# A change to a kernel

A Trainium2 kernel in raw Bass. Each change is traced through the code before it is run; then its result is given, and at the end why.

## The inputs

The reference program's inputs, by name, type and shape:

~~~text
x: float32 [6250, 256]
src: int32 [100000]
dst: int32 [100000]
edge_attr_12: float32 [100000, 12]
edge_attr_16: float32 [100000, 16]
edge_type_7: int32 [100000]
edge_type_8: int32 [100000]
edge_weight: float32 [100000]
L0_gnn_Ws1: float32 [256, 256]
L0_gnn_Wd1: float32 [256, 256]
L0_gnn_as1: float32 [8, 32]
L0_gnn_ad1: float32 [8, 32]
L0_gnn_We1: float32 [16, 256]
L0_gnn_ae1: float32 [8, 32]
L0_gnn_te1: float32 [7, 256]
L0_gnn_Wo1: float32 [256, 256]
L0_gnn_bo1: float32 [256]
L0_gnn_b1: float32 [256]
L0_gnn_lg1: float32 [256]
L0_gnn_lb1: float32 [256]
L0_gnn_Ws2: float32 [256, 256]
L0_gnn_Wd2: float32 [256, 256]
L0_gnn_as2: float32 [8, 32]
L0_gnn_ad2: float32 [8, 32]
L0_gnn_We2: float32 [16, 256]
L0_gnn_ae2: float32 [8, 32]
L0_gnn_te2: float32 [7, 256]
L0_gnn_Wo2: float32 [256, 256]
L0_gnn_bo2: float32 [256]
L0_gnn_b2: float32 [256]
L0_gnn_lg2: float32 [256]
L0_gnn_lb2: float32 [256]
L0_gnn_bng1: float32 [256]
L0_gnn_bnb1: float32 [256]
L0_gnn_bng2: float32 [256]
L0_gnn_bnb2: float32 [256]
L1_gnn_W_node_to_message: float32 [64, 256]
L1_gnn_W_radial_to_message: float32 [64, 12]
L1_gnn_W_lin1: float32 [64, 64]
L1_gnn_W_lin2: float32 [64, 64]
L1_gnn_b_lin2: float32 [64]
L1_gnn_W_message_to_node: float32 [256, 64]
L2_gnn_weight: float32 [8, 256, 256]
L2_gnn_sl_w: float32 [256, 256]
L2_gnn_sl_b: float32 [256]
L3_gnn_W: float32 [256, 256]
L3_gnn_a1: float32 [256, 1]
L3_gnn_a2: float32 [256, 1]
~~~

## The kernel

This version passes the check below. Parts that the changes do not touch are left out, as marked.

~~~python
from contextlib import ExitStack
import numpy as np
import concourse.bass as bass
from concourse import mybir
F32 = mybir.dt.float32
I32 = mybir.dt.int32
BF16 = mybir.dt.bfloat16
ALU = mybir.AluOpType
ACT = mybir.ActivationFunctionType
AX_X = mybir.AxisListType.X
P = 128
N_NODES = 6250
N_EDGES = 100000
D = 256
# ... lines 15 to 21 left out
FILT = 64
NEG_SLOPE = 0.2
EPS = 1e-5
# ... lines 25 to 27 left out
NT = -(-N_NODES // NPT)
# ... lines 29 to 37 left out
SETS = 4
# ... lines 39 to 42 left out
SCH = -(-S // P)
# ... lines 44 to 52 left out
CT = 5
NCK = NT // CT
assert NT % CT == 0 and NCK % 2 == 0
NORM_STEPS = 2 * CT + 1
CHUNK_ORDER = [(True, 0)] + [x for t in range(1, CT) for x in ((True, t), (False, t - 1))] + [(False, CT - 1)]
PAIR_ORDER = [(True, 0)] + [x for t in range(1, 2 * CT) for x in ((True, t), (False, t - 1))] + [(False, 2 * CT - 1)]
K_ACC = 2
RING = 12
# ... lines 61 to 66 left out
class Chain:
    def __init__(self, eng, sem, per=0):
        self.eng, self.sem, self.per = eng, sem, per
        self.base, self.k = 0, 0
    def turn(self, n):
        self.base, self.k = n * self.per, 0
    def do(self, ins):
        ins.then_inc(self.sem, 1)
        self.k += 1
    def wait(self):
        self.eng.wait_ge(self.sem, self.base + self.k)
    def link(self, ins):
        self.do(ins)
        self.wait()
    def close(self):
        assert self.k == self.per, (self.k, self.per)
def buf_maker(nc, ctx, prefix):
    def sb(name, shape, dt=F32):
        return ctx.enter_context(nc.sbuf_tensor(f"{prefix}_{name}", shape, dt))
# ... lines 86 to 88 left out
def phase_constants(nc, m, sem):
    ready = sem("iota_ready")
    step = sem("const_step")
    with ExitStack() as ctx:
        sb, _ = buf_maker(nc, ctx, "const")
# ... lines 94 to 97 left out
            def _(pool):
                nc.gpsimd.iota(iota_i[:], pattern=[[1, S]], base=0, channel_multiplier=0).then_inc(ready, 1)
                nc.gpsimd.iota(pidx_i[:], pattern=[[1, 1]], base=0, channel_multiplier=1).then_inc(ready, 1)
# ... lines 101 to 116 left out
def phase_index(nc, m, d, sem):
    loaded = sem("edges_loaded")
    tiles_ready = sem("edge_rows_ready")
    step = sem("index_step")
    moved = sem("slot_moved")
    taken = sem("slot_taken")
# ... lines 123 to 125 left out
    stored = sem("carried_stored")
# ... lines 127 to 129 left out
        sb, ps = buf_maker(nc, ctx, "ix")
# ... lines 131 to 154 left out
            def _(sp):
                flat = d.dst_ext.rearrange("t p -> (t p)")
                for name, at in (("dst", P), ("dprev", P - 1)):
                    sp.dma_start(raw[name][:], flat[at:at + TP * P].rearrange("(c t p) -> t c p", c=TCH, p=P)).then_inc(loaded, 16)
                sp.dma_start(raw["src"][:], d.src.rearrange("(c t) p -> t c p", c=TCH)).then_inc(loaded, 16)
                sp.dma_start(raw["rel"][:], d.type8.rearrange("(c t) p -> t c p", c=TCH)).then_inc(loaded, 16)
                sp.dma_start(rows[:, 3, :, :], d.weight.rearrange("(c t) p -> t c p", c=TCH)).then_inc(loaded, 16)
                with nc.allow_non_contiguous_dma(reason="one word per edge tile"):
                    sp.dma_start(dnext_raw[:], d.dst_ext[2:2 + TP, 0:1].rearrange("(c t) p -> t (c p)", c=TCH)).then_inc(loaded, 16)
# ... lines 164 to 292 left out
def phase_edge_weights(nc, m, d, w, sem):
    loaded = sem("weights_loaded")
    zeroed = sem("zeroed")
    step = sem("ew_step")
# ... lines 297 to 299 left out
        sb, ps = buf_maker(nc, ctx, "ew")
# ... lines 301 to 307 left out
            def _(sp):
                sp.wait_ge(zeroed, 1)
                for l in range(2):
                    sp.dma_start(wt[0:EDIM, l, :], w[f"We{l + 1}"]).then_inc(loaded, 16)
                    sp.dma_start(wt[32:39, l, :], w[f"te{l + 1}"]).then_inc(loaded, 16)
                    sp.dma_start(ae[:, l, :], w[f"ae{l + 1}"].rearrange("h (o c) -> o (h c)", o=1).to_broadcast([39, D])).then_inc(loaded, 16)
# ... lines 314 to 330 left out
            def _(pe):
                pe.wait_ge(folded, 1)
                nc.tensor.matmul(psum[:], pick[:], m.fold[:, 0:2 * H], start=True, stop=True).then_inc(self_ready, 1)
def phase_terms_rows(nc, m, d, sem):
# ... lines 335 to 345 left out
    stored = sem("terms_stored")
    zeroed = sem("attr_zeroed")
    x_ready = [sem(f"x_loaded{b}") for b in range(2)]
    t_ready = sem("x_turned")
# ... lines 350 to 356 left out
        sb, ps = buf_maker(nc, ctx, "et")
# ... lines 358 to 360 left out
        turn = [sb(f"turn{h}", [P, HALF * Q]) for h in range(2)]
# ... lines 362 to 486 left out
def phase_table_weights(nc, m, w, l, sem):
    loaded = sem("weights_loaded")
    step = sem("tw_step")
    with ExitStack() as ctx:
        sb, ps = buf_maker(nc, ctx, f"tw{l}")
        wd = sb("wd", [P, 2, D])
        av = sb("av", [P, 2, D])
        prod = sb("prod", [P, 2, 2, D])
        with nc.Block() as block:
            @block.sync
            def _(sp):
                sp.dma_start(m.w_table[:, :, 0:D], w[f"Ws{l}"].rearrange("(k p) n -> p k n", p=P)).then_inc(loaded, 16)
                sp.dma_start(wd[:], w[f"Wd{l}"].rearrange("(k p) n -> p k n", p=P)).then_inc(loaded, 16)
                sp.dma_start(av[:, 0, :], w[f"ad{l}"].rearrange("h (o c) -> o (h c)", o=1).to_broadcast([P, D])).then_inc(loaded, 16)
                sp.dma_start(av[:, 1, :], w[f"as{l}"].rearrange("h (o c) -> o (h c)", o=1).to_broadcast([P, D])).then_inc(loaded, 16)
            @block.vector
            def _(dve):
                ch = Chain(dve, step)
                dve.wait_ge(loaded, 4 * 16)
                for k in range(2):
                    ch.do(nc.vector.tensor_tensor(prod[:, k, 0, :], m.w_table[:, k, 0:D], av[:, 0, :], ALU.mult))
                    ch.do(nc.vector.tensor_tensor(prod[:, k, 1, :], wd[:, k, :], av[:, 1, :], ALU.mult))
                ch.wait()
                for k in range(2):
                    ch.do(nc.vector.tensor_reduce(m.w_table[:, k, D:D + 2 * H], prod[:, k, :, :].rearrange("p a (h c) -> p (a h) c", c=C), AX_X, ALU.add))
                ch.wait()
# ... lines 513 to 525 left out
def phase_attention(nc, m, d, l, sem):
    x_ready = [sem(f"rows_gathered{b}") for b in range(SETS)]
# ... lines 528 to 542 left out
    shift_ready = sem("shifted")
# ... lines 544 to 548 left out
    acc_done = sem("added")
# ... lines 550 to 555 left out
    with ExitStack() as ctx:
        sb, ps = buf_maker(nc, ctx, f"at{l}")
# ... lines 558 to 570 left out
        shifted = sb("shifted", [P, GROUP, H])
# ... lines 572 to 859 left out
def phase_places(nc, m, d, sem):
    turned = sem("places_turned")
    copied = sem("places_copied")
    stored = sem("places_stored")
    with ExitStack() as ctx:
        sb, ps = buf_maker(nc, ctx, "pl")
# ... lines 866 to 873 left out
            def _(pe):
                for c in range(SCH):
                    n = P if c < FULL else REST
                    nc.tensor.matmul(psum[c // 4][0:n, c % 4, :], m.loc[:, c * P:c * P + n], m.ident[:], start=True, stop=True)
                    ins = nc.tensor.matmul(psF[c // 4][0:n, c % 4, :], m.first[:, c * P:c * P + n], m.ident[:], start=True, stop=True)
                ins.then_inc(turned, 1)
            @block.vector
            def _(dve):
                dve.wait_ge(turned, 1)
                nc.vector.tensor_copy(rows[:, 0:4, :], psum[0][:])
                nc.vector.tensor_copy(rows[:, 4:FULL, :], psum[1][:, 0:FULL - 4, :])
                nc.vector.tensor_copy(rows[0:REST, FULL, :], psum[1][0:REST, FULL - 4, :])
                nc.vector.tensor_scalar(flags[:, 0:4, :], psF[0][:], -BIG, None, ALU.mult)
                nc.vector.tensor_scalar(flags[:, 4:FULL, :], psF[1][:, 0:FULL - 4, :], -BIG, None, ALU.mult)
                nc.vector.tensor_scalar(flags[0:REST, FULL, :], psF[1][0:REST, FULL - 4, :], -BIG, None, ALU.mult).then_inc(copied, 1)
            @block.sync
            def _(sp):
                sp.wait_ge(copied, 1)
                sp.dma_start(d.places[0:FULL * P, :].rearrange("(c p) e -> p c e", p=P), rows[:, 0:FULL, :]).then_inc(stored, 16)
                sp.dma_start(d.places[FULL * P:S + 2 * GROUP, :], rows[0:REST, FULL, :]).then_inc(stored, 16)
                for h in range(H):
                    sp.dma_start(d.flags[0:FULL * P, h, :].rearrange("(c p) e -> p c e", p=P), flags[:, 0:FULL, :]).then_inc(stored, 16)
                    sp.dma_start(d.flags[FULL * P:S + 2 * GROUP, h, :], flags[0:REST, FULL, :]).then_inc(stored, 16)
                sp.wait_ge(stored, 32 + 32 * H)
def phase_carry(nc, m, d, l, cagg, sem):
    zeroed = sem("tail_zeroed")
    loaded = sem("carry_loaded")
    step = sem("carry_step")
# ... lines 902 to 912 left out
    with ExitStack() as ctx:
        sb, ps = buf_maker(nc, ctx, f"cy{l}")
# ... lines 915 to 926 left out
        with nc.Block() as block:
            @block.sync
            def _(sp):
                sp.wait_ge(zeroed, 1)
                sp.dma_start(rows[:, 0:FULL, :], d.carry[0:FULL * P, :].rearrange("(c p) k -> p c k", p=P)).then_inc(loaded, 16)
                if S % P:
                    sp.dma_start(rows[0:S % P, FULL, :], d.carry[FULL * P:S, :]).then_inc(loaded, 16)
            @block.tensor
            def _(pe):
# ... lines 936 to 946 left out
                for g in range(KS // GROUP):
                    pe.load(regs, m.step_chunk[0:1, g * GROUP:(g + 1) * GROUP])
                    cs = [pe.snap(r, min_val=0, max_val=SCH - 1) for r in regs]
# ... lines 950 to 955 left out
            def _(act):
                act.wait_ge(diff_ready, 1)
                nc.scalar.activation(ex[:], diff[:], ACT.Exp).then_inc(ex_ready, 1)
# ... lines 959 to 1004 left out
def phase_factors(nc, m, d, l, cagg, fac, sem):
    step = sem("factor_step")
# ... lines 1007 to 1009 left out
        sb, ps = buf_maker(nc, ctx, f"fa{l}")
# ... lines 1011 to 1045 left out
            def _(act):
                act.wait_ge(diff_ready, 1)
                nc.scalar.activation(fac[:].rearrange("p a n h -> p (a n h)"), mm[:].rearrange("p a n h -> p (a n h)"), ACT.Exp).then_inc(ex_ready, 1)
def phase_project_norm(nc, m, d, w, l, h_dram, cagg, fac, bn, sem):
# ... lines 1050 to 1052 left out
    x_ready = [sem(f"xs_loaded{b}") for b in range(2)]
    h_ready = [sem(f"h_loaded{b}") for b in range(2)]
    carried = sem("carried_weighed")
    shifted = sem("h_shifted")
    step = sem("weigh_step")
    sum_ready = sem("weighed")
    t_ready = sem("turned")
# ... lines 1060 to 1062 left out
    st_step = sem("stats_step")
    eps_ready = sem("var_eps")
    sd_ready = sem("deviation")
    rs_step = sem("factor_step")
    rs_ready = sem("normal_factors")
# ... lines 1068 to 1075 left out
    with ExitStack() as ctx:
        sb, ps = buf_maker(nc, ctx, f"pj{l}")
        wo = sb("wo", [P, 2, D])
        bias = sb("bias", [1, 2, D])
# ... lines 1080 to 1086 left out
        st = sb("st", [P, CT, 6])
        mv = sb("mv", [P, NT, 2])
        rs = sb("rs", [P, 2, NT])
        shift = sb("shift", [P, NT])
# ... lines 1091 to 1100 left out
        with nc.Block() as block:
# ... lines 1102 to 1145 left out
            def _(dve):
# ... lines 1147 to 1149 left out
                rch = Chain(dve, rs_step)
                ych = Chain(dve, y_step)
                bch = Chain(dve, bn_step)
                def weigh(c):
                    b = c % 2
                    cs = slice(c * CT, (c + 1) * CT)
# ... lines 1156 to 1172 left out
                def factors(c):
                    cs = slice(c * CT, (c + 1) * CT)
                    dve.wait_ge(sd_ready, c + 1)
                    rch.link(v.reciprocal(rs[:, 1, cs], rs[:, 1, cs]))
                    v.scalar_tensor_tensor(out=shift[:, cs], in0=mv[:, cs, 0], scalar=-1.0, in1=rs[:, 1, cs], op0=ALU.mult, op1=ALU.mult).then_inc(rs_ready, 1)
                def finish(c):
                    y = agg[:, c * CT:(c + 1) * CT, 0:D]
                    dve.wait_ge(n_ready, c * CT + CT)
                    dve.wait_ge(par_ready, 64)
                    ych.link(v.tensor_tensor(y, y, par[:, 0, :].unsqueeze(1).to_broadcast([P, CT, D]), ALU.mult))
                    dve.wait_ge(shifted, c + 1)
                    v.tensor_tensor(y, y, h[c % 2][:], ALU.add).then_inc(y_ready, 1)
# ... lines 1185 to 1210 left out
                def turn(n):
                    q = n % 2
                    if n >= 2:
                        pe.wait_ge(t_copied, n - 1)
                    for k in range(2):
                        ins = nc.tensor.transpose(psT[q][:, k, :], s1[n // CT % 2][:, n % CT, k * P:(k + 1) * P], m.ident[:])
                    ins.then_inc(t_ready, 1)
# ... lines 1218 to 1284 left out
def phase_rows(nc, m, d, kind, bn, weights, table, width, sem):
# ... lines 1286 to 1288 left out
    step = sem("apply_step")
    y_done = sem("rows_ready")
    y_stored = [sem(f"rows_stored{b}") for b in range(2)]
    t_ready = sem("turned")
# ... lines 1293 to 1295 left out
    stored = [sem(f"table_stored{b}") for b in range(2)]
    eps_ready = sem("var_eps")
    sd_ready = sem("deviation")
    held = sem("held")
    PER = NORM_STEPS + 4 if kind == "x1" else 2
    with ExitStack() as ctx:
        sb, ps = buf_maker(nc, ctx, f"rw{kind}")
# ... lines 1303 to 1306 left out
        st = sb("st", [P, CT, 6])
        mv = sb("mv", [P, CT, 2])
        sd = sb("sd", [P, 2, CT])
# ... lines 1310 to 1411 left out
def phase_conv_weights(nc, m, w, sem):
    loaded = sem("weights_loaded")
    ready = sem("joined")
    step = sem("copied")
    with ExitStack() as ctx:
        sb, ps = buf_maker(nc, ctx, "cw")
# ... lines 1418 to 1427 left out
            def _(sp):
                sp.dma_start(wn[:], w["c_W_node_to_message"]).then_inc(loaded, 16)
                sp.dma_start(l1T[:], w["c_W_lin1_T"]).then_inc(loaded, 16)
                sp.dma_start(l2[:], w["c_W_lin2"]).then_inc(loaded, 16)
                sp.dma_start(b2[:], w["c_b_lin2"].rearrange("(k o) -> k o", o=1)).then_inc(loaded, 16)
                sp.dma_start(wmT[:], w["c_W_message_to_node_T"]).then_inc(loaded, 16)
                sp.dma_start(m.w_radial[:], w["c_W_radial_to_message_T"]).then_inc(loaded, 16)
            @block.tensor
            def _(pe):
                pe.wait_ge(loaded, 6 * 16)
                for k in range(2):
                    nc.tensor.matmul(psI[:, k, :], wn[:, k * P:(k + 1) * P], l1T[:], start=True, stop=True)
                nc.tensor.matmul(psB[:], b2[:], wmT[:], start=True, stop=True)
                nc.tensor.matmul(psO[:], l2[:], wmT[:], start=True, stop=True).then_inc(ready, 1)
            @block.vector
            def _(dve):
                ch = Chain(dve, step)
                dve.wait_ge(ready, 1)
                ch.do(nc.vector.tensor_copy(m.w_conv_in[:], psI[:]))
                ch.do(nc.vector.tensor_copy(m.w_conv_out[:], psO[:]))
                ch.do(nc.vector.tensor_copy(m.b_conv_out[:], psB[:]))
                dve.wait_ge(loaded, 6 * 16)
                ch.wait()
def phase_cutoff(nc, m, d, sem):
    step = sem("cut_step")
# ... lines 1453 to 1456 left out
    turn = 2.0 * np.pi
    with ExitStack() as ctx:
        sb, _ = buf_maker(nc, ctx, "cut")
# ... lines 1460 to 1464 left out
            def _(sp):
                sp.dma_start(m.w_tile[:], d.w_tile).then_inc(w_loaded, 16)
                sp.dma_start(m.src_tile[:], d.src_tile).then_inc(rows_loaded, 16)
                sp.dma_start(m.rel_tile[:], d.rel_tile).then_inc(rows_loaded, 16)
                sp.wait_ge(rows_loaded, 32)
# ... lines 1470 to 1485 left out
            def _(act):
                act.wait_ge(arg_ready, 1)
                nc.scalar.activation(r[:], u[:], ACT.Sin).then_inc(sin_ready, 1)
# ... lines 1489 to 1496 left out
def phase_conv_messages(nc, m, d, sem):
    K = FILT + 1
    SETS_X = RING // 2
    x_ready = [sem(f"rows_gathered{b}") for b in range(SETS_X)]
# ... lines 1501 to 1508 left out
    acc_done = sem("added")
    zeroed = sem("zeroed")
    iota_ready = sem("iota_ready")
    with ExitStack() as ctx:
        sb, ps = buf_maker(nc, ctx, "conv")
# ... lines 1514 to 1517 left out
        prod = sb("prod", [P, GROUP, FILT])
# ... lines 1519 to 1522 left out
        with nc.Block() as block:
# ... lines 1524 to 1539 left out
            def _(sp):
                def load_attr(g, r, turn):
                    sp.wait_ge(f_ready, g + 1)
                    sp.dma_start(attr[r % 2][:], d.attr12_T[:, bass.ds(g * (GROUP * P), GROUP * P)]).then_inc(attr_ready[r % 2], 16)
                tile_turns(sp, load_attr, 0)
# ... lines 1545 to 1579 left out
            def _(act):
                def index(g, r, turn):
                    b = r % SETS_X
                    if not (isinstance(g, int) and g < SETS_X):
                        per = 2 * turn - 1 if r < SETS_X else 2 * turn
                        act.wait_ge(x_ready[b], per * (16 * GROUP) + 16 * GROUP)
                    nc.scalar.copy(idx[b][:], m.src_tile[:, bass.ds(g * GROUP, GROUP)]).then_inc(idx_ready, 1)
                tile_turns(act, index, 1)
            @block.vector
            def _(dve):
# ... lines 1590 to 1602 left out
                def messages(g, r, per):
# ... lines 1604 to 1610 left out
                    nc.vector.tensor_tensor(to[:, :, 0:FILT], prod[:], m.cut[:, at].unsqueeze(2).to_broadcast([P, GROUP, FILT]), ALU.mult).then_inc(msg_ready, 1)
# ... lines 1612 to 1640 left out
def phase_rel_messages(nc, m, d, x, sem):
# ... lines 1642 to 1645 left out
    x_ready = [sem(f"rows_gathered{b}") for b in range(RING)]
# ... lines 1647 to 1650 left out
    acc_done = sem("added")
# ... lines 1652 to 1654 left out
    with ExitStack() as ctx:
        sb, ps = buf_maker(nc, ctx, "rel")
# ... lines 1657 to 1660 left out
        with nc.Block() as block:
            @block.gpsimd
            def _(pool):
                def gather(g, r, turn):
# ... lines 1665 to 1668 left out
                    for j in range(GROUP):
                        at = (r * GROUP + j) * D
                        pool.indirect_dma_start(x[:, at:at + D], None, d.rel_table[:, :],
                                                bass.IndirectOffsetOnAxis(ap=idx[r][:, j:j + 1], axis=0)).then_inc(x_ready[r], 16)
# ... lines 1673 to 1675 left out
            def _(sp):
                with sp.Fori(0, NT + 1) as it:
                    sp.wait_ge(hot_ready, it * 2 + 1)
                    for k in range(K_ACC):
                        sp.dma_start(d.acc[k][bass.ds(it * P, P), :], m.zeros[:]).then_inc(acc_zeroed, 16)
                sp.wait_ge(acc_zeroed, 16 * K_ACC * (NT + 1))
            @block.tensor
            def _(pe):
# ... lines 1684 to 1697 left out
                with pe.Fori(0, NG // RING - 1) as it:
                    for r in range(RING):
                        pe.wait_ge(x_ready[r], it * (16 * GROUP) + 16 * GROUP)
                        sums(it * RING + r, r)
                for g in range(NG - NG % RING - RING, NG):
                    if g < NTG:
                        pe.wait_ge(x_ready[g % RING], g // RING * (16 * GROUP) + 16 * GROUP)
# ... lines 1705 to 1707 left out
            def _(act):
                def index(g, r, turn):
                    if not (isinstance(g, int) and g < RING):
                        act.wait_ge(x_ready[r], turn * (16 * GROUP))
                    nc.scalar.copy(idx[r][:], m.rel_tile[:, bass.ds(g * GROUP, GROUP)]).then_inc(idx_ready, 1)
                tile_turns(act, index, 1)
            @block.vector
            def _(dve):
# ... lines 1716 to 1721 left out
                def onehots(g, b):
                    at = bass.ds(g * GROUP, GROUP)
                    nc.vector.tensor_tensor(hot[b][:], psI[:].unsqueeze(1).to_broadcast([P, GROUP, P]),
                                            m.loc[:, at].unsqueeze(2).to_broadcast([P, GROUP, P]), ALU.is_equal).then_inc(hot_ready, 1)
# ... lines 1726 to 1744 left out
def chunk_of(dram, c):
    return dram[bass.ds(c * CT, CT), :, :].rearrange("t p k -> p t k")
def norm_chunk(v, dve, ch, y, st, mv, sd, eps_ready, sd_ready, done, held, c):
    for t in range(CT):
        ch.do(v.bn_stats(st[:, t, :], y[:, t, :]))
    ch.wait()
    dve.sem_inc(held, 1)
    for t in range(CT):
        ch.do(v.bn_aggr(mv[:, t, :], st[:, t, :]))
    ch.wait()
    v.tensor_scalar(sd[:, 0, :], mv[:, :, 1], EPS, None, ALU.add).then_inc(eps_ready, 1)
    dve.wait_ge(sd_ready, c + 1)
    ch.link(v.reciprocal(sd[:, 1, :], sd[:, 1, :]))
    for t in range(CT):
        ins = v.tensor_scalar(y[:, t, :], y[:, t, :], mv[:, t, 0:1], sd[:, 1, t:t + 1], ALU.subtract, ALU.mult)
    ins.then_inc(done, 1)
def phase_conv_rel(nc, m, d, w, sem):
# ... lines 1762 to 1766 left out
    co_ready = sem("out_ready")
    taken = sem("out_taken")
    y_done = sem("y_done")
    step = sem("norm_step")
    eps_ready = sem("var_eps")
    sd_ready = sem("deviation")
    held = sem("held")
    t_ready = sem("hT_ready")
# ... lines 1775 to 1779 left out
    stored = [sem(f"rows_stored{b}") for b in range(2)]
# ... lines 1781 to 1783 left out
    with ExitStack() as ctx:
        sb, ps = buf_maker(nc, ctx, "cr")
# ... lines 1786 to 1792 left out
        st = sb("st", [P, CT, 6])
        mv = sb("mv", [P, CT, 2])
        sd = sb("sd", [P, 2, CT])
# ... lines 1796 to 1803 left out
        def chunks(eng, body):
            with eng.Fori(0, NCK // 2 - 1) as it:
# ... lines 1806 to 1815 left out
        with nc.Block() as block:
            @block.sync
            def _(sp):
                for b in range(2):
                    sp.dma_start(x[b][:], chunk_of(d.h, b)).then_inc(x_in[b], 16)
# ... lines 1821 to 1824 left out
                for b in range(2):
                    sp.sem_inc(stored[b], 16)
                    sp.sem_inc(base_stored[b], 16)
                def chunk(c, b, turn):
                    if not (isinstance(c, int) and c >= NCK - 2):
                        sp.wait_ge(y_done, c + 1)
                        sp.dma_start(x[b][:], chunk_of(d.h, c + 2)).then_inc(x_in[b], 16)
                    for t in range(CT):
# ... lines 1833 to 1838 left out
                        sp.dma_start(d.rel_table.rearrange("(r n) k -> n r k", r=N_REL)[bass.ds(n * P, P), :, :], rows[q][:]).then_inc(stored[q], 16)
                chunks(sp, chunk)
                for b in range(2):
                    sp.wait_ge(stored[b], 16 * (NT // 2 + 1))
                    sp.wait_ge(base_stored[b], 16 * (NT // 2 + 1))
            @block.tensor
            def _(pe):
# ... lines 1846 to 1850 left out
                def conv_out(n, q):
                    pe.wait_ge(ct_copied, n + 1)
                    if not (isinstance(n, int) and n == 0):
                        pe.wait_ge(taken, n)
                    nc.tensor.matmul(psCO[:], m.ones[0:1, :], m.b_conv_out[:], start=True, stop=False)
                    nc.tensor.matmul(psCO[:], aT[q][:], m.w_conv_out[:], start=False, stop=True).then_inc(co_ready, 1)
                def turn(n, yb, t):
                    if not (isinstance(n, int) and n == 0):
                        pe.wait_ge(t_copied, n)
                    for k in range(2):
                        ins = nc.tensor.transpose(psT[:, k, :], y[yb][:, t, k * P:(k + 1) * P], m.ident[:])
                    ins.then_inc(t_ready, 1)
# ... lines 1863 to 1872 left out
                pe.wait_ge(y_done, 1)
                turn(0, 0, 0)
                def chunk(c, b, it):
                    for t in range(CT):
# ... lines 1877 to 1899 left out
                        if t == CT - 1 and more(c):
                            pe.wait_ge(y_done, c + 2)
# ... lines 1902 to 1904 left out
            def _(act):
# ... lines 1906 to 1915 left out
                def root(c):
                    act.wait_ge(eps_ready, c + 1)
                    nc.scalar.activation(sd[:, 1, :], sd[:, 0, :], ACT.Sqrt).then_inc(sd_ready, 1)
                def turned(n, q):
                    act.wait_ge(t_ready, n + 1)
# ... lines 1921 to 1932 left out
                def chunk(c, b, it):
                    for t in range(CT):
# ... lines 1935 to 1946 left out
                        act.wait_ge(stored[q], use_of(b, t, it) * 16 + 16)
# ... lines 1948 to 1959 left out
            def _(dve):
                v = nc.vector
                ch = Chain(dve, step, NORM_STEPS)
                v.tensor_scalar(m.deg[:].unsqueeze(2), m.sums[:].rearrange("p (n k) -> p n k", k=FILT + 1)[:, :, FILT:FILT + 1], 1.0, None, ALU.max)
                dve.sem_inc(o_copied[0], 2)
                def conv_add(n, yb, t, turn):
# ... lines 1966 to 1968 left out
                    v.tensor_tensor(y[yb][:, t, :], psCO[:], x[yb][:, t, :], ALU.add).then_inc(taken, 1)
                def norm(c, yb):
                    ch.turn(c)
                    dve.wait_ge(taken, c * CT + CT)
                    norm_chunk(v, dve, ch, y[yb], st, mv, sd, eps_ready, sd_ready, y_done, held, c)
                    ch.close()
                for t in range(CT):
                    conv_add(t, 0, t, 0)
                norm(0, 0)
                dve.wait_ge(y_done, 1)
                def chunk(c, b, it):
                    for t in range(CT):
# ... lines 1981 to 1987 left out
                        dve.wait_ge(stored[q], use_of(b, t, it) * 16 + 16)
# ... lines 1989 to 1996 left out
                        if t == CT - 2 and more(c):
                            dve.wait_ge(t_ready, n + 2)
                            norm(c + 1, 1 - b)
                chunks(dve, chunk)
                dve.wait_ge(o_copied[0], 2 * NT + 2)
def phase_gate(nc, m, d, w, sem):
# ... lines 2003 to 2005 left out
    step = sem("norm_step")
    in_ready = [sem(f"base_loaded{b}") for b in range(2)]
    added = sem("base_added")
    y_done = sem("x3_ready")
    stored = [sem(f"x3_stored{b}") for b in range(2)]
    eps_ready = sem("var_eps")
    sd_ready = sem("deviation")
    held = sem("held")
    t_ready = sem("x3T_ready")
# ... lines 2015 to 2018 left out
    with ExitStack() as ctx:
        sb, ps = buf_maker(nc, ctx, "ga")
# ... lines 2021 to 2026 left out
        st = sb("st", [P, CT, 6])
        mv = sb("mv", [P, CT, 2])
        sd = sb("sd", [P, 2, CT])
# ... lines 2030 to 2035 left out
        with nc.Block() as block:
            @block.sync
            def _(sp):
                sp.dma_start(wsup[:, :, 0:D], w["s_W"].rearrange("(k p) n -> p k n", p=P)).then_inc(w_ready, 16)
                sp.dma_start(a2[:], w["s_a2"].rearrange("k o -> o k").to_broadcast([P, D])).then_inc(w_ready, 16)
                with sp.Fori(0, NCK // 2) as it:
                    for b in range(2):
                        c = it * 2 + b
                        sp.wait_ge(added, c + 1)
                        sp.dma_start(base[b][:], chunk_of(d.base, c)).then_inc(in_ready[b], 16)
            @block.gpsimd
            def _(pool):
                with pool.Fori(0, NCK // 2) as it:
                    for b in range(2):
                        c = it * 2 + b
                        pool.wait_ge(y_done, c + 1)
                        pool.sem_inc(held, 1)
                        pool.dma_start(chunk_of(d.h, c), y[b][:]).then_inc(stored[b], 16)
                for b in range(2):
                    pool.wait_ge(stored[b], 16 * (NCK // 2))
            @block.tensor
            def _(pe):
                pe.wait_ge(ws_ready, 1)
                pe.sem_inc(t_ready, 2 * CT)
                pe.sem_inc(o_ready, 2)
                with pe.Fori(0, NCK // 2) as it:
                    for b in range(2):
                        c = it * 2 + b
                        pe.wait_ge(y_done, c + 1)
                        for turned, t in CHUNK_ORDER:
                            q = (b * CT + t) % 2
                            n = c * CT + t
                            if turned:
# ... lines 2069 to 2071 left out
                                ins.then_inc(t_ready, 1)
# ... lines 2073 to 2079 left out
            def _(act):
                act.sem_inc(t_copied, 2)
                act.sem_inc(o_copied, 2)
                with act.Fori(0, NCK // 2) as it:
                    for b in range(2):
                        c = it * 2 + b
                        act.wait_ge(eps_ready, c + 1)
                        nc.scalar.activation(sd[:, 1, :], sd[:, 0, :], ACT.Sqrt).then_inc(sd_ready, 1)
                        for turned, t in CHUNK_ORDER:
                            q = (b * CT + t) % 2
                            n = c * CT + t
                            if turned:
                                act.wait_ge(t_ready, n + 1 + 2 * CT)
# ... lines 2093 to 2098 left out
                nc.scalar.activation(gate[:].unsqueeze(2), gated[:, :, D:D + 1], ACT.Sigmoid).then_inc(gate_ready, 1)
            @block.vector
            def _(dve):
                v = nc.vector
                wch = Chain(dve, wstep)
                dve.sem_inc(added, 2)
                dve.wait_ge(w_ready, 32)
                wch.link(v.tensor_tensor(wa[:], wsup[:, :, 0:D], a2[:].unsqueeze(1).to_broadcast([P, 2, D]), ALU.mult))
                v.tensor_reduce(wsup[:, :, D:D + 1], wa[:], AX_X, ALU.add).then_inc(ws_ready, 1)
                ch = Chain(dve, step, NORM_STEPS + 2)
                def chunk(c, b, turn, reused):
                    ch.turn(c)
                    cs = bass.ds(c * CT, CT)
                    if reused:
                        dve.wait_ge(stored[b], turn * 16)
                    dve.wait_ge(t_ready, c * CT + CT)
                    ch.link(v.reciprocal(deg[:], m.deg[:, cs]))
                    ch.link(v.tensor_tensor(y[b][:], sums[:, cs, 0:D], deg[:].unsqueeze(2).to_broadcast([P, CT, D]), ALU.mult))
                    dve.wait_ge(in_ready[b], turn * 16 + 16)
                    v.tensor_tensor(y[b][:], y[b][:], base[b][:], ALU.add).then_inc(added, 1)
                    dve.wait_ge(added, c + 3)
                    norm_chunk(v, dve, ch, y[b], st, mv, sd, eps_ready, sd_ready, y_done, held, c)
                    ch.close()
                for b in range(2):
                    chunk(b, b, 0, False)
                with dve.Fori(1, NCK // 2) as it:
# ... lines 2125 to 2127 left out
                for t in range(0, NT, NT // 2):
                    ts = slice(t, t + NT // 2)
                    wch.do(v.tensor_tensor(gated[:, ts, 0:D], gated[:, ts, 0:D], gate[:, ts].unsqueeze(2).to_broadcast([P, NT // 2, D]), ALU.mult))
                wch.do(v.tensor_copy(gated[:, :, D:D + 1], gate[:].unsqueeze(2)))
                wch.wait()
def phase_scatter(nc, m, d, sem):
    K = D + 1
    HALF = GROUP // 2
    step = sem("prepare_step")
# ... lines 2137 to 2149 left out
    done = [sem(f"scattered{k}") for k in range(K_ACC)]
    NTURN = NG // SETS
    PER = 2
    with ExitStack() as ctx:
        sb, ps = buf_maker(nc, ctx, "sc")
# ... lines 2155 to 2167 left out
        rows = [sb(f"rows{b}", [P, GROUP, K]) for b in range(2)]
# ... lines 2169 to 2171 left out
        with nc.Block() as block:
            @block.gpsimd
            def _(pool):
                def scatter(g, b, first):
                    pool.wait_ge(idx_ready, g + 1)
                    for j in range(GROUP):
                        i = g * GROUP + j
                        k = j % K_ACC
                        pool.wait_ge(r_copied, i + 1)
                        if not (first and j < K_ACC):
                            pool.wait_ge(done[k], (g * (GROUP // K_ACC) + j // K_ACC) * 16)
                        pool.sem_inc(passed, 1)
                        pool.indirect_dma_start(d.acc[k][0:NR + P, :], bass.IndirectOffsetOnAxis(ap=idx[b][:, j:j + 1], axis=0),
# ... lines 2185 to 2187 left out
                with pool.Fori(1, NTURN) as it:
                    for b in range(SETS):
                        scatter(it * SETS + b, b, False)
                for k in range(K_ACC):
                    pool.wait_ge(done[k], 16 * (S // K_ACC))
            @block.tensor
            def _(pe):
# ... lines 2195 to 2211 left out
                def row(g, b, j, ns):
# ... lines 2213 to 2216 left out
                    nc.tensor.matmul(psR[j % 4][:, 0:K], pick[b % 2][:, j, :], m.gated[:, bass.ds(ns[j] * K, K)], start=True, stop=True).then_inc(r_ready, 1)
# ... lines 2218 to 2220 left out
                with pe.Fori(0, NTURN) as it:
# ... lines 2222 to 2235 left out
            def _(act):
# ... lines 2237 to 2242 left out
                def copy_row(g, b, j):
                    i = g * GROUP + j
                    act.wait_ge(r_ready, i + 1)
                    act.wait_ge(passed, i + K_ACC + 1)
                    nc.scalar.copy(rows[b % 2][:, j, :], psR[j % 4][:, 0:K]).then_inc(r_copied, 1)
# ... lines 2248 to 2251 left out
                with act.Fori(0, NTURN) as it:
# ... lines 2253 to 2264 left out
            def _(dve):
                v = nc.vector
                ch = Chain(dve, step)
                gch = Chain(dve, gstep, PER)
# ... lines 2269 to 2274 left out
                ch.wait()
# ... lines 2276 to 2283 left out
                def prepare(g, b):
# ... lines 2285 to 2288 left out
                    v.tensor_tensor(diag[:], m.ident[:].unsqueeze(1).to_broadcast([P, GROUP, P]), src.unsqueeze(2).to_broadcast([P, GROUP, P]), ALU.mult).then_inc(diag_ready, 1)
                    dve.wait_ge(b_ready, g * 2 + 2)
                    for j in range(GROUP):
                        i = g * GROUP + j
                        ins = v.tensor_scalar(hot[:, j, :], m.iota[:, 0:P], m.loc[:, bass.ds(i, 1)], m.w_slot[:, bass.ds(i, 1)], ALU.is_equal, ALU.mult)
                    ins.then_inc(hot_ready, 1)
                    dve.wait_ge(s_ready, g + 2)
                    dve.wait_ge(gstep, g * PER + PER)
                    for h in range(2):
                        hs = slice(h * HALF, (h + 1) * HALF)
                        ins = v.tensor_tensor(same[:, hs, :], psS[h][:], srcv[:, bass.ds(g * GROUP + h * HALF, HALF)].unsqueeze(2).to_broadcast([P, HALF, P]), ALU.is_equal)
                    ins.then_inc(same_ready, 1)
                    dve.wait_ge(same_ready, g + 2)
                    gch.link(v.tensor_tensor(low[:], same[:], later[:].unsqueeze(1).to_broadcast([P, GROUP, P]), ALU.mult))
                    gch.link(v.tensor_reduce(count[:], low[:], AX_X, ALU.add))
                    dve.wait_ge(passed, g * GROUP)
                    v.scalar_tensor_tensor(out=idxf[:], in0=count[:], scalar=0.0, in1=delta[:, gs], op0=ALU.is_equal, op1=ALU.mult).then_inc(idxf_ready, 1)
                    dve.wait_ge(idxf_ready, g + 1)
                    v.tensor_scalar(idx[b][:], idxf[:], own[:, 1:2], None, ALU.add).then_inc(idx_ready, 1)
                    gch.close()
                prepare(0, 0)
                with dve.Fori(0, NTURN) as it:
                    for b in range(SETS):
                        prepare(it * SETS + b + 1, (b + 1) % SETS)
def phase_last(nc, m, d, w, out, sem):
# ... lines 2314 to 2438 stand in the diff
        def sb(name, shape, dt=F32):
            return ctx.enter_context(nc.sbuf_tensor(name, shape, dt))
        SX = S + 2 * GROUP
        m.iota = sb("iota", [P, S])
        m.pidx = sb("pidx", [P, 1])
        m.ones = sb("ones", [P, P])
        m.zeros = sb("zeros", [P, D + 1])
        m.minus_one = sb("minus_one", [1, P])
        m.ident = sb("ident", [P, P])
        m.mask = sb("mask", [P, 2])
        m.is_p0 = sb("is_p0", [P, 1])
        m.node_mask = sb("node_mask", [P, 2, P])
        m.src_slot = sb("src_slot", [P, S + 4 * GROUP], I32)
        m.w_slot = sb("w_slot", [P, SX])
        m.first = sb("first", [P, SX])
        m.loc = sb("loc", [P, SX])
        m.loc_m = sb("loc_m", [P, SX])
        m.tring = sb("tring", [1, SX], I32)
        m.nrow = sb("nrow", [1, SX], I32)
        m.deg = sb("deg", [P, NT])
        m.carry_b = sb("carry_b", [H, S])
        m.carry_col = sb("carry_col", [P, SCH])
        m.step_chunk_f = sb("step_chunk_f", [P, KS])
# ... lines 2462 to 2466 left out
            def sem(s):
                sems.append(nc.alloc_semaphore(name=f"{name}_{s}"))
                return sems[-1]
# ... lines 2470 to 2508 left out
        gat_ctx.close()
# ... lines 2510 to 2527 left out
def kernel(**inputs):
# ... lines 2529 to 2582 left out
    d.acc = [dram(f"acc{k}", (NR + P, D + 1)) for k in range(K_ACC)]
# ... lines 2584 to 2590 left out
~~~

## The check

Each version is built for the chip and then run in the instruction-level simulator with its race detector on. The run must end, and the outputs must be finite and agree with the reference within bounds. A version can fail by a data race, a semaphore race, a deadlock, NaN or inf, wrong values, a read of memory that it has not written, or a refusal by the build. The simulator fills memory that was never written with NaN and refuses most reads of bytes that still belong to an earlier tile.

## Change 1, to the kernel above

~~~diff
--- before.py
+++ after.py
@@ -2314,125 +2314,135 @@
     K = D + 1
     a_ready = sem("a1_loaded")
     t_ready = [sem(f"tables_loaded{b}") for b in range(2)]
-    added = sem("tables_added")
+    taken = sem("tables_taken")
     step = sem("sum_step")
-    nstep = sem("norm_step")
     abs_ready = sem("abs")
     exp_ready = sem("exp")
     log_arg = sem("one_plus_exp")
     log_ready = sem("log")
     soft_step = sem("softplus_step")
     x_ready = [sem(f"x3_loaded{b}") for b in range(2)]
+    shifted = sem("x3_plus_positive")
     neg_ready = sem("negative_part")
     elu_ready = sem("elu")
-    y_done = sem("out_ready")
-    stored = [sem(f"out_stored{b}") for b in range(2)]
+    joined = sem("joined")
+    st_step = sem("stats_step")
     eps_ready = sem("var_eps")
     sd_ready = sem("deviation")
-    held = sem("held")
+    rs_step = sem("factor_step")
+    rs_ready = sem("normal_factors")
+    y_done = sem("out_ready")
+    stored = sem("out_stored")
     with ExitStack() as ctx:
         sb, _ = buf_maker(nc, ctx, "la")
         a1 = sb("a1", [P, D])
         o = sb("o", [P, NT, D])
+        u = sb("u", [P, NT, D])
         t = [sb(f"t{b}", [P, K_ACC, CT, K]) for b in range(2)]
-        norm = sb("norm", [P, CT])
+        norm = sb("norm", [P, NT])
         no_node = sb("no_node", [P, NT])
-        prod = sb("prod", [P, CT, D])
+        p = [sb(f"p{b}", [P, CT, D]) for b in range(2)]
         z = sb("z", [P, NT])
         e = sb("e", [P, NT])
-        x = [sb(f"x{b}", [P, CT, D]) for b in range(2)]
-        y = [sb(f"y{b}", [P, CT, D]) for b in range(2)]
         st = sb("st", [P, CT, 6])
-        mv = sb("mv", [P, CT, 2])
-        sd = sb("sd", [P, 2, CT])
+        mv = sb("mv", [P, NT, 2])
+        rs = sb("rs", [P, 2, NT])
+        shift = sb("shift", [P, NT])
+        def cs(c):
+            return slice(c * CT, (c + 1) * CT)
         with nc.Block() as block:
             @block.sync
             def _(sp):
                 sp.dma_start(a1[:], w["s_a1"].rearrange("k o -> o k").to_broadcast([P, D])).then_inc(a_ready, 16)
-                with sp.Fori(0, NCK // 2) as it:
-                    for b in range(2):
-                        c = it * 2 + b
-                        sp.wait_ge(added, c + 1)
-                        for k in range(K_ACC):
-                            sp.dma_start(t[b][:, k, :, :], d.acc[k][bass.ds(c * (CT * P), CT * P), :].rearrange("(t p) k -> p t k", p=P)).then_inc(t_ready[b], 16)
-                with sp.Fori(0, NCK // 2) as it:
-                    for b in range(2):
-                        c = it * 2 + b
-                        sp.wait_ge(y_done, c + 1)
-                        sp.dma_start(x[b][:], chunk_of(d.h, c)).then_inc(x_ready[b], 16)
-            @block.gpsimd
-            def _(pool):
-                with pool.Fori(0, NCK // 2) as it:
-                    for b in range(2):
-                        c = it * 2 + b
-                        pool.wait_ge(y_done, c + 3)
-                        pool.sem_inc(held, 1)
-                        pool.dma_start(chunk_of(out, c), y[b][:]).then_inc(stored[b], 16)
-                for b in range(2):
-                    pool.wait_ge(stored[b], 16 * (NCK // 2))
+                for c in range(NCK):
+                    if c >= 2:
+                        sp.wait_ge(taken, c - 1)
+                    for k in range(K_ACC):
+                        sp.dma_start(t[c % 2][:, k, :, :], d.acc[k][c * (CT * P):(c + 1) * (CT * P), :].rearrange("(t p) k -> p t k", p=P)).then_inc(t_ready[c % 2], 16)
+                    sp.dma_start(u[:, cs(c), :], d.h[c * CT:(c + 1) * CT, :, :].rearrange("t p k -> p t k")).then_inc(x_ready[c % 2], 16)
+                for c in range(NCK):
+                    sp.wait_ge(y_done, c * CT + CT)
+                    sp.dma_start(out[c * CT:(c + 1) * CT, :, :].rearrange("t p k -> p t k"), u[:, cs(c), :]).then_inc(stored, 16)
+                sp.wait_ge(stored, 16 * NCK)
             @block.scalar
             def _(act):
                 act.wait_ge(abs_ready, 1)
                 nc.scalar.activation(e[:], e[:], ACT.Exp).then_inc(exp_ready, 1)
                 act.wait_ge(log_arg, 1)
                 nc.scalar.activation(e[:], e[:], ACT.Ln).then_inc(log_ready, 1)
-                with act.Fori(0, NCK // 2) as it:
-                    for b in range(2):
-                        c = it * 2 + b
+                for c in range(NCK + 3):
+                    if c < NCK:
                         act.wait_ge(neg_ready, c + 1)
-                        nc.scalar.activation(prod[:], y[b][:], ACT.Exp).then_inc(elu_ready, 1)
-                        act.wait_ge(eps_ready, c + 1)
-                        nc.scalar.activation(sd[:, 1, :], sd[:, 0, :], ACT.Sqrt).then_inc(sd_ready, 1)
+                        nc.scalar.activation(p[c % 2][:], p[c % 2][:], ACT.Exp).then_inc(elu_ready, 1)
+                    if c >= 3:
+                        act.wait_ge(rs_ready, (c - 3) // 2 + 1)
+                        for n in range((c - 3) * CT, (c - 2) * CT):
+                            y = u[:, n, :]
+                            nc.scalar.activation(y, y, ACT.Identity, bias=shift[:, n:n + 1], scale=rs[:, 1, n:n + 1]).then_inc(y_done, 1)
+                    if c >= 2 and c % 2 == 0 and c <= NCK:
+                        act.wait_ge(eps_ready, c)
+                        ps = slice((c - 2) * CT, c * CT)
+                        nc.scalar.activation(rs[:, 1, ps], rs[:, 0, ps], ACT.Sqrt).then_inc(sd_ready, 1)
             @block.vector
             def _(dve):
                 v = nc.vector
-                ch = Chain(dve, step, K_ACC + 3)
-                dve.sem_inc(added, 2)
+                ch = Chain(dve, step)
                 sch = Chain(dve, soft_step)
+                tch = Chain(dve, st_step)
+                rch = Chain(dve, rs_step)
                 sch.do(v.tensor_scalar(no_node[:, 0:NT - 1], m.mask[:, 0:1].to_broadcast([P, NT - 1]), -1.0, 1.0, ALU.mult, ALU.add))
                 sch.do(v.tensor_scalar(no_node[:, NT - 1:NT], m.mask[:, 1:2], -1.0, 1.0, ALU.mult, ALU.add))
                 sch.wait()
                 dve.wait_ge(a_ready, 16)
-                with dve.Fori(0, NCK // 2) as it:
-                    for b in range(2):
-                        c = it * 2 + b
-                        cs = bass.ds(c * CT, CT)
-                        ch.turn(c)
-                        dve.wait_ge(t_ready[b], it * (16 * K_ACC) + 16 * K_ACC)
-                        for k in range(1, K_ACC):
-                            ch.link(v.tensor_tensor(t[b][:, 0, :, :], t[b][:, 0, :, :], t[b][:, k, :, :], ALU.add))
-                        ch.link(v.tensor_tensor(norm[:].unsqueeze(2), t[b][:, 0, :, D:K], no_node[:, cs].unsqueeze(2), ALU.add))
-                        ch.link(v.reciprocal(norm[:], norm[:]))
-                        v.tensor_tensor(o[:, cs, :], t[b][:, 0, :, 0:D], norm[:].unsqueeze(2).to_broadcast([P, CT, D]), ALU.mult).then_inc(added, 1)
-                        dve.wait_ge(added, c + 3)
-                        ch.link(v.tensor_tensor(prod[:], o[:, cs, :], a1[:].unsqueeze(1).to_broadcast([P, CT, D]), ALU.mult))
-                        ch.link(v.tensor_reduce(z[:, cs], prod[:], AX_X, ALU.add))
-                        ch.close()
+                for c in range(NCK):
+                    b = c % 2
+                    dve.wait_ge(t_ready[b], (c // 2 + 1) * 16 * K_ACC)
+                    for k in range(1, K_ACC):
+                        ch.link(v.tensor_tensor(t[b][:, 0, :, :], t[b][:, 0, :, :], t[b][:, k, :, :], ALU.add))
+                    ch.link(v.tensor_tensor(norm[:, cs(c)].unsqueeze(2), t[b][:, 0, :, D:K], no_node[:, cs(c)].unsqueeze(2), ALU.add))
+                    ch.link(v.reciprocal(norm[:, cs(c)], norm[:, cs(c)]))
+                    v.tensor_tensor(o[:, cs(c), :], t[b][:, 0, :, 0:D], norm[:, cs(c)].unsqueeze(2).to_broadcast([P, CT, D]), ALU.mult).then_inc(taken, 1)
+                    dve.wait_ge(taken, c + 1)
+                    dve.wait_ge(x_ready[b], (c // 2 + 1) * 16)
+                    v.scalar_tensor_tensor(out=u[:, cs(c), :], in0=o[:, cs(c), :], scalar=0.0, in1=u[:, cs(c), :], op0=ALU.max, op1=ALU.add).then_inc(shifted, 1)
+                    ch.link(v.tensor_tensor(p[b][:], o[:, cs(c), :], a1[:].unsqueeze(1).to_broadcast([P, CT, D]), ALU.mult))
+                    ch.do(v.tensor_reduce(z[:, cs(c)], p[b][:], AX_X, ALU.add))
+                ch.wait()
                 sch.link(v.scalar_tensor_tensor(out=e[:], in0=z[:], scalar=-1.0, in1=z[:], op0=ALU.mult, op1=ALU.min))
                 dve.sem_inc(abs_ready, 1)
                 dve.wait_ge(exp_ready, 1)
                 v.tensor_scalar(e[:], e[:], 1.0, None, ALU.add).then_inc(log_arg, 1)
                 dve.wait_ge(log_ready, 1)
                 sch.link(v.scalar_tensor_tensor(out=z[:], in0=z[:], scalar=0.0, in1=e[:], op0=ALU.max, op1=ALU.add))
-                nch = Chain(dve, nstep, NORM_STEPS + 2)
-                dve.sem_inc(y_done, 2)
-                def finish(c, b, turn, reused):
-                    nch.turn(c)
-                    cs = bass.ds(c * CT, CT)
-                    if reused:
-                        dve.wait_ge(stored[b], turn * 16)
-                    v.scalar_tensor_tensor(out=y[b][:], in0=o[:, cs, :], scalar=0.0, in1=z[:, cs].unsqueeze(2).to_broadcast([P, CT, D]), op0=ALU.min, op1=ALU.mult).then_inc(neg_ready, 1)
+                def negative(c):
+                    if c >= 2:
+                        dve.wait_ge(joined, c - 1)
+                    v.scalar_tensor_tensor(out=p[c % 2][:], in0=o[:, cs(c), :], scalar=0.0, in1=z[:, cs(c)].unsqueeze(2).to_broadcast([P, CT, D]), op0=ALU.min, op1=ALU.mult).then_inc(neg_ready, 1)
+                def join(c):
                     dve.wait_ge(elu_ready, c + 1)
-                    nch.link(v.scalar_tensor_tensor(out=y[b][:], in0=o[:, cs, :], scalar=0.0, in1=prod[:], op0=ALU.max, op1=ALU.add))
-                    dve.wait_ge(x_ready[b], turn * 16 + 16)
-                    nch.link(v.scalar_tensor_tensor(out=y[b][:], in0=y[b][:], scalar=-1.0, in1=x[b][:], op0=ALU.add, op1=ALU.add))
-                    norm_chunk(v, dve, nch, y[b], st, mv, sd, eps_ready, sd_ready, y_done, held, c)
-                    nch.close()
-                for b in range(2):
-                    finish(b, b, 0, False)
-                with dve.Fori(1, NCK // 2) as it:
-                    for b in range(2):
-                        finish(it * 2 + b, b, it, True)
+                    dve.wait_ge(shifted, c + 1)
+                    v.scalar_tensor_tensor(out=u[:, cs(c), :], in0=p[c % 2][:], scalar=-1.0, in1=u[:, cs(c), :], op0=ALU.add, op1=ALU.add).then_inc(joined, 1)
+                    dve.wait_ge(joined, c + 1)
+                    for i in range(CT):
+                        tch.do(v.bn_stats(st[:, i, :], u[:, c * CT + i, :]))
+                    tch.wait()
+                    for i in range(CT):
+                        tch.do(v.bn_aggr(mv[:, c * CT + i, :], st[:, i, :]))
+                    tch.wait()
+                    v.tensor_scalar(rs[:, 0, cs(c)], mv[:, cs(c), 1], EPS, None, ALU.add).then_inc(eps_ready, 1)
+                def factors(q):
+                    qs = slice(q * 2 * CT, (q + 1) * 2 * CT)
+                    dve.wait_ge(sd_ready, q + 1)
+                    rch.link(v.reciprocal(rs[:, 1, qs], rs[:, 1, qs]))
+                    v.scalar_tensor_tensor(out=shift[:, qs], in0=mv[:, qs, 0], scalar=-1.0, in1=rs[:, 1, qs], op0=ALU.mult, op1=ALU.mult).then_inc(rs_ready, 1)
+                negative(0)
+                for c in range(1, NCK + 2):
+                    if c < NCK:
+                        negative(c)
+                    if c >= 3 and c % 2 == 1:
+                        factors((c - 3) // 2)
+                    if c - 1 < NCK:
+                        join(c - 1)
 def build(nc, d, w, out):
     m = Mem()
     with ExitStack() as ctx:
~~~

### Trace

1. Hunks in the diff's order.
 - Semaphores: `added`, `nstep`, `held` and the pair `stored[b]` go. `taken`, `shifted`, `joined`, `st_step`, `rs_step`, `rs_ready` and a single `stored` come.
 - Buffers: `x`, `y`, `prod`, `sd` go. `u` [P,NT,D], `p[0..1]`, `rs`, `shift` come, and `norm` and `mv` widen to NT. A helper `cs(c)` is added.
 - SP: unrolled loop loading `t[c % 2]` and `u[:, cs(c), :]`, then the stores, which move here from the Pool queue.
 - ACT: Exp in place on `p`, Sqrt per two chunks, and normalisation by Identity with scale and bias.
 - DVE: unrolled sum loop with an added `shifted` write of `u`, then `negative`, `join`, `factors`.

2. Space. One chunk of `p` is 5*256*4 = 5120 B. Removed `prod`, `x`, `y` are 25600 B; added `p` is 10240 B and `u` is NT*1024 B. `NPT` and the tensors live beside this phase are left out, so the total cannot be formed and no verdict rests on it.

3. Does each `t` load order against its last reader? SP at c=2 runs `sp.wait_ge(taken, c - 1)`, that is taken >= 1. Chunk 0's `taken` comes from the multiply that reads `t[0]`, after links on the K_ACC add, the norm add and the reciprocal. So `t[0]` is finished with. The wait on `t_ready[0]` for 32 precedes that `taken`, so both chunk-0 loads are complete before chunk 2's loads post to `t_ready[0]`. At c=3 the same holds with taken >= 2 and `t_ready[1]`. Closed by the position of `dve.wait_ge(t_ready[b], ...)` ahead of `then_inc(taken, 1)`.

4. Is the same true of `x_ready`, which now rides in the same loop? The SP line is `sp.dma_start(u[:, cs(c), :], ...).then_inc(x_ready[c % 2], 16)`. Its only gate is also `taken`. On DVE the order for chunk c is: the multiply with `.then_inc(taken, 1)`, then `dve.wait_ge(taken, c + 1)`, then `dve.wait_ge(x_ready[b], (c // 2 + 1) * 16)`. The `x_ready` wait comes after the increment that releases SP.

5. Hand run of the first trips.
 - SP issues t loads 0, u load 0 (x_ready[0] += 16), t loads 1, u load 1 (x_ready[1] += 16), then waits for taken >= 1.
 - DVE gets t_ready[0] = 32, sums, and raises taken to 1. Nothing so far has waited on u load 0.
 - SP passes, issues t loads 2 and then u load 2, which also posts to x_ready[0].
 - DVE waits x_ready[0] >= 16. Both u load 0 and u load 2 may be in flight and both may supply counts, for example 10 from load 0 and 6 from load 2.
 The wait for 16 can thus be met by increments of different DMAs.

6. Could something else order u load 0 before u load 2? Both are issued by SP, after t loads on the same queue. The Trainium skill's DMA page says completion is not FIFO per issuing engine, and that two in-flight DMAs sharing one semaphore let a wait pass before the first has landed; it asks for one semaphore per in-flight slot. `t_ready[0]` reaching 32 speaks only for the t loads, which SP issued before u load 0. No wait on `x_ready` precedes `taken` anywhere. The suspicion stands.

7. Middle and last trips. At c=5, u load 5 needs taken >= 4, which chunk 3 raises before waiting x_ready[1] >= 32; u load 3 may still be open. For the last, c = NCK-1, the gate is taken >= NCK-2, raised by chunk NCK-3, and the pattern is the same. Every pair (c, c+2) overlaps. A consequence would be `scalar_tensor_tensor(out=u[:, cs(c), :], ...)` reading `u` bytes that have not landed.

8. Contrast with the removed code: x load c waited `y_done >= c + 1`. `y_done` starts at 2, so this needs `finish(c - 2)`, which itself waited `x_ready[b]`. The old wait carried the ordering that the move to the `taken` gate drops.

9. `p` reuse. In the sum loop, `tensor_reduce` on `p[b]` is a `ch.do`, and the next chunk's first `ch.link` waits for it before `p[b]` is rewritten two chunks later. After the loop `ch.wait()` covers the last reduces before `negative(0)`. `negative(c)` for c >= 2 waits joined >= c-1, raised by `join(c-2)`, the last reader. Closed there.

10. Deadlock across ACT and DVE. DVE: negative(0), negative(1), join(0), negative(2), join(1), negative(3), factors(0), join(2). ACT c=2 needs neg_ready 3, then eps_ready 2 from join(1), and raises sd_ready 1. factors(0) needs sd_ready 1. ACT c=3 needs neg_ready 4, issued before factors(0), then rs_ready 1. Elu 3 for join(2) came at ACT c=2. At the end, ACT c=NCK waits eps_ready NCK from join(NCK-1), whose elu came at ACT c=NCK-1; DVE c=NCK+1 runs the last factors; ACT c=NCK+1 and NCK+2 use it. No cycle.

11. Normalisation values. `rs[:, 1]` is the reciprocal of the root and `shift` is -mean times it, so Identity gives (u-mean)*rs. `rch.link` waits between the reciprocal and `shift`, and `rs_ready` follows. `bn_stats` on a chunk is done (`tch.wait`) before `eps_ready`, so ACT's in-place overwrite of `u` is ordered.
 The `u` sum is max(o,0)+h, then +exp-1, equal to the old value. `st` reuse is behind `tch.wait`.

12. Stores. SP waits `y_done >= c*CT+CT`; ACT raises it once per tile, in order. The single `stored` is waited only at its total, 16*NCK, so mixing of its increments is harmless.

13. Weighing. Data flow, arithmetic and the ACT/DVE handshake hold. The one fault is the shared `x_ready[b]`: chunk c+2's `u` load is released by `taken` before the wait for chunk c's load, so that wait can be met by different increments. Nothing on any schedule orders the two, so the race detector is expected to report a semaphore race. An unseen space refusal is the lesser possibility.

Verdict before the run: it fails with a semaphore race (chance of passing: 7 in 100).

### Result

The version failed with a semaphore race.

~~~text
SemaphoreRace: SP (I-35082) increments semaphore 126:last_x3_loaded0 from 16 to 32 and is not ordered after DVE (I-35244)'s wait for it >= 16, which can be met by SP (I-35075) (incremented it to 16) and also by this update: on hardware the wait may pass after either.
~~~

## Trying a fix

Steps 4 and 5 found this fault. Semaphore 126 is `x_ready[0]`. SP's I-35075 and I-35082 are the `u` loads of chunks 0 and 2, and DVE's I-35244 is chunk 0's wait for 16. That wait must precede the multiply raising `taken`. The same line serves `x_ready[1]`.

~~~diff
--- before.py
+++ after.py
@@ -2402,7 +2402,7 @@
                     ch.link(v.tensor_tensor(norm[:, cs(c)].unsqueeze(2), t[b][:, 0, :, D:K], no_node[:, cs(c)].unsqueeze(2), ALU.add))
                     ch.link(v.reciprocal(norm[:, cs(c)], norm[:, cs(c)]))
+                    dve.wait_ge(x_ready[b], (c // 2 + 1) * 16)
                     v.tensor_tensor(o[:, cs(c), :], t[b][:, 0, :, 0:D], norm[:, cs(c)].unsqueeze(2).to_broadcast([P, CT, D]), ALU.mult).then_inc(taken, 1)
                     dve.wait_ge(taken, c + 1)
-                    dve.wait_ge(x_ready[b], (c // 2 + 1) * 16)
                     v.scalar_tensor_tensor(out=u[:, cs(c), :], in0=o[:, cs(c), :], scalar=0.0, in1=u[:, cs(c), :], op0=ALU.max, op1=ALU.add).then_inc(shifted, 1)
                     ch.link(v.tensor_tensor(p[b][:], o[:, cs(c), :], a1[:].unsqueeze(1).to_broadcast([P, CT, D]), ALU.mult))
~~~

Chunk c + 2's `u` load waits for `taken >= c + 1`, now raised after DVE's wait for chunk c's load, so its increment is ordered after that wait. SP issues each `u` load before it waits for the next chunk, so no cycle forms. Counts and buffers stay the same. The build already reached the race check; what remains is a second fault hidden behind the first, which the other steps make unlikely. Chance of passing: 91 in 100.

The patched version passed the check.

The pass confirms that the wait placed ahead of `taken` orders every pair of `u` loads c and c + 2, on both semaphores; the patched version was not run on a chip. It cures the fault. It gives up an overlap: the multiply into `o` reads no `u`, yet now waits for the `u` load. "That wait must precede the multiply raising `taken`" is too strict: SP could instead wait on `shifted` before the `u` load alone.

## Why change 1 failed

The deciding rule stands in the message and on the Trainium skill's DMA page: when two DMAs in flight share a semaphore, early engine completions of the later one can fill the count. Before the change the gate was `y_done`, which follows the `x_ready` wait of `finish` two chunks earlier. With the `taken` gate a chip could add `u` rows that have not landed; harm there is possible on the page's measurement, not run here.

The trace in hindsight. Steps 4 and 5 decided it, and step 6 rightly refused queue order as a cure. The sentence of step 6 that no wait on `x_ready` precedes `taken` anywhere is too wide: it holds within one chunk, while chunk 0's wait does precede chunk 1's `taken`. Step 11's "equal to the old value" holds only up to rounding, since the additions are made in another order. The pass of the patched version bears out, for the simulator, the handshake of step 10, the values of step 11, the stores of step 12 and the space left open in step 2, since those lines are unchanged. Step 2 rested on left-out lines and drew no verdict from them.

To carry over. When a load is moved under another load's gate, and loads share a semaphore, check that the gate orders each later load after the consumer's wait for the earlier one on that semaphore, or after the increments which that wait counts.
